# Shared-expert weights copied once into a contiguous DRAM scratch, and the weight fetches redirected to it

A Trainium2 kernel in raw Bass, reviewed for correctness before it was run.

## The reference

~~~python
import numpy as np
import jax
import jax.numpy as jnp
def _softmax(x, axis=-1):
    return jax.nn.softmax(x, axis=axis)
def _gelu(x):
    return jax.nn.gelu(x, approximate=True)
def _silu(x):
    return jax.nn.silu(x)
def _sigmoid(x):
    return jax.nn.sigmoid(x)
def _layernorm(x, axis=-1, eps=1e-05):
    m = jnp.mean(x, axis=axis, keepdims=True)
    v = jnp.var(x, axis=axis, keepdims=True)
    return (x - m) / jnp.sqrt(v + eps)
def _scatter_add(tgt, idx, src, axis=0):
    return tgt.at[idx].add(src)
def _segment_sum(src, seg, n):
    return jax.ops.segment_sum(src, seg, n)
kernel_name = 'mk_flamingo_gated_d1_seqx_r4_1a95cb'
def setup_inputs(seed: int=0):
    np.random.seed(seed)
    _w = jnp.asarray
    def _rec_inputs():
        import jax
        import jax.numpy as jnp
        _rk = jax.random.key(seed)
        x = -0.0003929 + 0.9999 * jax.random.normal(jax.random.fold_in(_rk, 1), (8, 100, 512), jnp.float32)
        _lenS = 100 - jax.random.randint(jax.random.fold_in(_rk, 7), (8,), 0, max(1, 100 // 4) + 1, jnp.int32)
        _lenS2 = 361 - jax.random.randint(jax.random.fold_in(_rk, 8), (8,), 0, max(1, 361 // 4) + 1, jnp.int32)
        _ctx_1024P = jax.random.normal(jax.random.fold_in(_rk, 11), (8, 16, 256), jnp.float32)
        _ctx_1024c = jax.random.dirichlet(jax.random.fold_in(_rk, 511), 0.3 * jnp.ones((16,), jnp.float32), (8, 361))
        _ctx_1024t = jnp.einsum('bsk,bkd->bsd', _ctx_1024c, _ctx_1024P)
        _ctx_1024t = _ctx_1024t * jax.lax.rsqrt(jnp.mean(jnp.square(_ctx_1024t)) + 1e-12) * 0.953939
        ctx_1024 = -0.000494167 + 1.00018 * (_ctx_1024t + 0.3 * jax.random.normal(jax.random.fold_in(_rk, 611), (8, 361, 256), jnp.float32))
        _validS = jnp.arange(100)[None, :] < _lenS[:, None]
        _validS2 = jnp.arange(361)[None, :] < _lenS2[:, None]
        _causal = jnp.tril(jnp.ones((100, 100), dtype=bool))
        mask_BxS2_bf1 = jnp.ones((8, 361), dtype=bool)
        _g = jax.random.normal(jax.random.fold_in(_rk, 9001), (2, 1), jnp.float32)
        _g = jnp.sign(_g) * jnp.maximum(jnp.abs(_g), 1.0) + (_g == 0) * 1.0
        g_xattn = _g[0]
        g_ffn = _g[1]
        return (x, ctx_1024, mask_BxS2_bf1, g_xattn, g_ffn)
    x, ctx_1024, mask_BxS2_bf1, g_xattn, g_ffn = _rec_inputs()
    def _L0_xattn_setup():
        import jax, jax.numpy as jnp
        import numpy as np
        N_HEADS = 16
        N_KV_HEADS = 8
        HEAD_DIM = 128
        D_TEXT = 512
        D_VISION = 256
        GROUPS = N_HEADS // N_KV_HEADS
        key = jax.random.key(seed)
        ks = jax.random.split(key, 6)
        B, T_text, T_vis = (4, 512, 144)
        text_hidden = jax.random.normal(ks[0], (B, T_text, D_TEXT), dtype=jnp.float32)
        vision_tokens = jax.random.normal(ks[1], (B, T_vis, D_VISION), dtype=jnp.float32)
        vision_mask = jnp.ones((B, T_vis), dtype=bool)
        s = 0.02
        Wq = jax.random.normal(ks[2], (D_TEXT, N_HEADS * HEAD_DIM), dtype=jnp.float32) * s
        Wk = jax.random.normal(ks[3], (D_VISION, N_KV_HEADS * HEAD_DIM), dtype=jnp.float32) * s
        Wv = jax.random.normal(ks[4], (D_VISION, N_KV_HEADS * HEAD_DIM), dtype=jnp.float32) * s
        Wo = jax.random.normal(ks[5], (N_HEADS * HEAD_DIM, D_TEXT), dtype=jnp.float32) * s
        return {'text_hidden': text_hidden, 'vision_tokens': vision_tokens, 'vision_mask': vision_mask, 'Wq': Wq, 'Wk': Wk, 'Wv': Wv, 'Wo': Wo}
    _L0_xattn_all = _L0_xattn_setup()
    _L0_xattn_in = {k: v for k, v in _L0_xattn_all.items() if k in ('Wq', 'Wk', 'Wv', 'Wo')}
    del _L0_xattn_all
    def _L0_ffn_setup():
        import jax, jax.numpy as jnp
        import numpy as np
        HID = 512
        N_HEADS = 16
        N_KV = 16
        HEAD_DIM = HID // N_HEADS
        N_EXP = 8
        TOP_K = 2
        MOE_I = 352
        SH_I = 1408
        EPS = 1e-06
        ROPE_THETA = 1000000.0
        def _rms(x, w):
            v = jnp.mean(jnp.square(x), axis=-1, keepdims=True)
            return x * jax.lax.rsqrt(v + EPS) * w
        def _rope(q, k):
            S, D = (q.shape[1], q.shape[-1])
            inv = 1.0 / ROPE_THETA ** (jnp.arange(0, D, 2, dtype=jnp.float32) / D)
            freqs = jnp.arange(S, dtype=jnp.float32)[:, None] * inv[None, :]
            emb = jnp.concatenate([freqs, freqs], axis=-1)
            cos = jnp.cos(emb)[None, :, None, :]
            sin = jnp.sin(emb)[None, :, None, :]
            def rot(t):
                t1, t2 = (t[..., :D // 2], t[..., D // 2:])
                return jnp.concatenate([-t2, t1], axis=-1)
            return (q * cos + rot(q) * sin, k * cos + rot(k) * sin)
        key = jax.random.key(seed)
        ks = jax.random.split(key, 20)
        s = 0.02
        d = {'x': jax.random.normal(ks[0], (2, 256, HID), jnp.float32), 'w_ln1': jnp.ones((HID,), jnp.float32), 'wq': jax.random.normal(ks[1], (HID, N_HEADS * HEAD_DIM), jnp.float32) * s, 'bq': jnp.zeros((N_HEADS * HEAD_DIM,), jnp.float32), 'wk': jax.random.normal(ks[2], (HID, N_KV * HEAD_DIM), jnp.float32) * s, 'bk': jnp.zeros((N_KV * HEAD_DIM,), jnp.float32), 'wv': jax.random.normal(ks[3], (HID, N_KV * HEAD_DIM), jnp.float32) * s, 'bv': jnp.zeros((N_KV * HEAD_DIM,), jnp.float32), 'wo': jax.random.normal(ks[4], (N_HEADS * HEAD_DIM, HID), jnp.float32) * s, 'w_ln2': jnp.ones((HID,), jnp.float32), 'w_router': jax.random.normal(ks[5], (HID, N_EXP), jnp.float32) * s, 'w_gate_e': jax.random.normal(ks[6], (N_EXP, HID, MOE_I), jnp.float32) * s, 'w_up_e': jax.random.normal(ks[7], (N_EXP, HID, MOE_I), jnp.float32) * s, 'w_down_e': jax.random.normal(ks[8], (N_EXP, MOE_I, HID), jnp.float32) * s, 'w_sh_gate': jax.random.normal(ks[9], (HID, SH_I), jnp.float32) * s, 'w_sh_up': jax.random.normal(ks[10], (HID, SH_I), jnp.float32) * s, 'w_sh_down': jax.random.normal(ks[11], (SH_I, HID), jnp.float32) * s, 'w_sh_eg': jax.random.normal(ks[12], (HID, 1), jnp.float32) * s}
        return d
    _L0_ffn_all = _L0_ffn_setup()
    _L0_ffn_in = {k: v for k, v in _L0_ffn_all.items() if k in ('w_ln1', 'wq', 'bq', 'wk', 'bk', 'wv', 'bv', 'wo', 'w_ln2', 'w_router', 'w_gate_e', 'w_up_e', 'w_down_e', 'w_sh_gate', 'w_sh_up', 'w_sh_down', 'w_sh_eg')}
    del _L0_ffn_all
    return {'x': x, 'ctx_1024': ctx_1024, 'mask_BxS2_bf1': mask_BxS2_bf1, 'g_xattn': g_xattn, 'g_ffn': g_ffn, 'L0_xattn_Wq': _L0_xattn_in['Wq'], 'L0_xattn_Wk': _L0_xattn_in['Wk'], 'L0_xattn_Wv': _L0_xattn_in['Wv'], 'L0_xattn_Wo': _L0_xattn_in['Wo'], 'L0_ffn_w_ln1': _L0_ffn_in['w_ln1'], 'L0_ffn_wq': _L0_ffn_in['wq'], 'L0_ffn_bq': _L0_ffn_in['bq'], 'L0_ffn_wk': _L0_ffn_in['wk'], 'L0_ffn_bk': _L0_ffn_in['bk'], 'L0_ffn_wv': _L0_ffn_in['wv'], 'L0_ffn_bv': _L0_ffn_in['bv'], 'L0_ffn_wo': _L0_ffn_in['wo'], 'L0_ffn_w_ln2': _L0_ffn_in['w_ln2'], 'L0_ffn_w_router': _L0_ffn_in['w_router'], 'L0_ffn_w_gate_e': _L0_ffn_in['w_gate_e'], 'L0_ffn_w_up_e': _L0_ffn_in['w_up_e'], 'L0_ffn_w_down_e': _L0_ffn_in['w_down_e'], 'L0_ffn_w_sh_gate': _L0_ffn_in['w_sh_gate'], 'L0_ffn_w_sh_up': _L0_ffn_in['w_sh_up'], 'L0_ffn_w_sh_down': _L0_ffn_in['w_sh_down'], 'L0_ffn_w_sh_eg': _L0_ffn_in['w_sh_eg']}
def reference(x, ctx_1024, mask_BxS2_bf1, g_xattn, g_ffn, L0_xattn_Wq, L0_xattn_Wk, L0_xattn_Wv, L0_xattn_Wo, L0_ffn_w_ln1, L0_ffn_wq, L0_ffn_bq, L0_ffn_wk, L0_ffn_bk, L0_ffn_wv, L0_ffn_bv, L0_ffn_wo, L0_ffn_w_ln2, L0_ffn_w_router, L0_ffn_w_gate_e, L0_ffn_w_up_e, L0_ffn_w_down_e, L0_ffn_w_sh_gate, L0_ffn_w_sh_up, L0_ffn_w_sh_down, L0_ffn_w_sh_eg):
    import jax
    import jax.numpy as jnp
    def _L0_xattn_ref(text_hidden, vision_tokens, vision_mask, Wq, Wk, Wv, Wo):
        import jax, jax.numpy as jnp
        import numpy as np
        N_HEADS = 16
        N_KV_HEADS = 8
        HEAD_DIM = 128
        D_TEXT = 512
        D_VISION = 256
        GROUPS = N_HEADS // N_KV_HEADS
        B, T_text, _ = text_hidden.shape
        T_vis = vision_tokens.shape[1]
        scale = jnp.float32(np.sqrt(HEAD_DIM))
        q = (text_hidden @ Wq).reshape(B, T_text, N_HEADS, HEAD_DIM).transpose(0, 2, 1, 3)
        k = (vision_tokens @ Wk).reshape(B, T_vis, N_KV_HEADS, HEAD_DIM).transpose(0, 2, 1, 3)
        v = (vision_tokens @ Wv).reshape(B, T_vis, N_KV_HEADS, HEAD_DIM).transpose(0, 2, 1, 3)
        k = jnp.repeat(k, GROUPS, axis=1)
        v = jnp.repeat(v, GROUPS, axis=1)
        scores = jnp.einsum('bhtd,bhsd->bhts', q, k) / scale
        mask = vision_mask[:, None, None, :]
        scores = jnp.where(mask, scores, -jnp.inf)
        attn = jax.nn.softmax(scores, axis=-1)
        attn = jnp.nan_to_num(attn, nan=0.0)
        out = jnp.einsum('bhts,bhsd->bhtd', attn, v)
        out = out.transpose(0, 2, 1, 3).reshape(B, T_text, N_HEADS * HEAD_DIM)
        return out @ Wo
    def _L0_ffn_ref(x, w_ln1, wq, bq, wk, bk, wv, bv, wo, w_ln2, w_router, w_gate_e, w_up_e, w_down_e, w_sh_gate, w_sh_up, w_sh_down, w_sh_eg):
        import jax, jax.numpy as jnp
        import numpy as np
        HID = 512
        N_HEADS = 16
        N_KV = 16
        HEAD_DIM = HID // N_HEADS
        N_EXP = 8
        TOP_K = 2
        MOE_I = 352
        SH_I = 1408
        EPS = 1e-06
        ROPE_THETA = 1000000.0
        def _rms(x, w):
            v = jnp.mean(jnp.square(x), axis=-1, keepdims=True)
            return x * jax.lax.rsqrt(v + EPS) * w
        def _rope(q, k):
            S, D = (q.shape[1], q.shape[-1])
            inv = 1.0 / ROPE_THETA ** (jnp.arange(0, D, 2, dtype=jnp.float32) / D)
            freqs = jnp.arange(S, dtype=jnp.float32)[:, None] * inv[None, :]
            emb = jnp.concatenate([freqs, freqs], axis=-1)
            cos = jnp.cos(emb)[None, :, None, :]
            sin = jnp.sin(emb)[None, :, None, :]
            def rot(t):
                t1, t2 = (t[..., :D // 2], t[..., D // 2:])
                return jnp.concatenate([-t2, t1], axis=-1)
            return (q * cos + rot(q) * sin, k * cos + rot(k) * sin)
        B, S, H = x.shape
        h = _rms(x, w_ln1)
        q = (h @ wq + bq).reshape(B, S, N_HEADS, HEAD_DIM)
        k = (h @ wk + bk).reshape(B, S, N_KV, HEAD_DIM)
        v = (h @ wv + bv).reshape(B, S, N_KV, HEAD_DIM)
        q, k = _rope(q, k)
        rep = N_HEADS // N_KV
        if rep > 1:
            k = jnp.repeat(k, rep, axis=2)
            v = jnp.repeat(v, rep, axis=2)
        scores = jnp.einsum('bqhd,bkhd->bhqk', q, k) * HEAD_DIM ** (-0.5)
        causal = jnp.tril(jnp.ones((S, S), bool))
        scores = jnp.where(causal[None, None], scores, jnp.finfo(scores.dtype).min)
        attn = jax.nn.softmax(scores, axis=-1)
        ctx = jnp.einsum('bhqk,bkhd->bqhd', attn, v).reshape(B, S, N_HEADS * HEAD_DIM)
        x = x + ctx @ wo
        h = _rms(x, w_ln2).reshape(B * S, H)
        logits = h @ w_router
        probs = jax.nn.softmax(logits, axis=-1)
        top_w, top_i = jax.lax.top_k(probs, TOP_K)
        combine = jnp.sum(jax.nn.one_hot(top_i, N_EXP, dtype=h.dtype) * top_w[..., None], axis=1)
        g = jnp.einsum('th,ehi->eti', h, w_gate_e)
        u = jnp.einsum('th,ehi->eti', h, w_up_e)
        y = jnp.einsum('eti,eih->eth', jax.nn.silu(g) * u, w_down_e)
        routed = jnp.einsum('eth,te->th', y, combine)
        sh = jax.nn.silu(h @ w_sh_gate) * (h @ w_sh_up) @ w_sh_down
        sh = sh * jax.nn.sigmoid(h @ w_sh_eg)
        x = x + (routed + sh).reshape(B, S, H)
        return x
    x = x + jnp.tanh(g_xattn[0]) * _L0_xattn_ref(_layernorm(x, axis=-1), ctx_1024, mask_BxS2_bf1, L0_xattn_Wq, L0_xattn_Wk, L0_xattn_Wv, L0_xattn_Wo)
    x = x + jnp.tanh(g_ffn[0]) * _L0_ffn_ref(_layernorm(x, axis=-1), L0_ffn_w_ln1, L0_ffn_wq, L0_ffn_bq, L0_ffn_wk, L0_ffn_bk, L0_ffn_wv, L0_ffn_bv, L0_ffn_wo, L0_ffn_w_ln2, L0_ffn_w_router, L0_ffn_w_gate_e, L0_ffn_w_up_e, L0_ffn_w_down_e, L0_ffn_w_sh_gate, L0_ffn_w_sh_up, L0_ffn_w_sh_down, L0_ffn_w_sh_eg)
    return x
_drawn_inputs = setup_inputs
def setup_inputs(seed=0):
    import zlib
    import numpy as np
    out = dict(_drawn_inputs(seed))
    spreads = {'L0_ffn_w_ln1': (1.0, 0.2),
     'L0_ffn_bq': (0.0, 0.479),
     'L0_ffn_bk': (0.0, 0.8),
     'L0_ffn_bv': (0.0, 0.1),
     'L0_ffn_w_ln2': (1.0, 0.2)}
    factors = {'L0_xattn_Wq': 6.956, 'L0_xattn_Wk': 6.616}
    for name, (base, spread) in spreads.items():
        noise = np.random.default_rng([zlib.crc32(name.encode()), seed]).standard_normal(out[name].shape)
        drawn = base * np.exp(spread * noise) if base else spread * noise
        out[name] = jnp.asarray(drawn.astype(out[name].dtype))
    for name, factor in factors.items():
        out[name] = (out[name] * factor).astype(out[name].dtype)
    return out
~~~

## The kernel before

This version passed the check below.

Parts that the change does not touch are left out, as marked.

~~~python
from contextlib import ExitStack
from itertools import chain
import numpy as np
import concourse.bass as bass
from concourse import mybir
F = mybir.dt.float32
R = mybir.dt.float32r
BF = mybir.dt.bfloat16
U8 = mybir.dt.uint8
U32 = mybir.dt.uint32
I32 = mybir.dt.int32
ALU = mybir.AluOpType
ACT = mybir.ActivationFunctionType
AX = mybir.AxisListType.X
B, T, D = 8, 100, 512
S, C = 361, 256
SP = 362
NH, NKV, HD = 16, 8, 128
FH, FD = 16, 32
NE, EI = 8, 352
HB = 4
HT = HB * T
TT = B * T
KD = D // 128
CH = [(0, 128), (128, 128), (256, S - 256)]
NJ = 11
NB = 20
NP = 7
EC = [(0, 128), (128, 128), (256, EI - 256)]
XROWS = 2600
XW = D + NE + 1
TROWS = TT + 128
NS = HB * NKV
BIG = 2.0 ** 100
SB_START = 16512
SB_END = 229344
XS = float(1.0 / np.sqrt(np.float32(HD)))
FS = float(FD) ** -0.5
CONST = {"zero": 1, "eps": 3, "pad": 7, "causal": 10, "router": 11, "numbers": 19, "orders": 25, "split": 27}
ROUTE = {"order": 2, ("sg", 0): 5, "picks": 6, ("sg", 1): 8, "pad": 10, "eid": 11, "pos": 12, "idx": 13, "mine": 14}
SWAP = [(i + 16) % 32 for i in range(32)]
WO_AT = (NS - 6, NS, NS + 1, NS + 2)
AHEAD = {"x": 3, "f": 4, "e": 4}
SLOTS = {"x": 4, "f": 6, "e": 6}
class Region:
    def __init__(self, nc, start, end=SB_END):
        self.nc, self.at, self.end = nc, start, end
    def place(self, name, shape, dt=F):
        n = int(np.prod(shape[1:])) * {F: 4, R: 4, BF: 2, U8: 1, U32: 4, I32: 4}[dt]
        t = self.nc.alloc_sbuf_tensor_at(name, shape, dt, offset=self.at)
        self.at += (n + 31) // 32 * 32
        assert self.at <= self.end, (name, self.at, self.end)
        return t
    def ring(self, name, n, shape, dt=F):
        return [self.place(f"{name}{i}", shape, dt) for i in range(n)]
class Waiter:
    def __init__(self, eng):
        self.eng, self.met = eng, {}
    def wait_ge(self, semaphore, value):
        if self.met.get(id(semaphore), 0) < value:
            self.met[id(semaphore)] = value
            self.eng.wait_ge(semaphore, value)
def f32(ap):
    return ap.bitcast(F)
ROOT_TABLE = "natural_log_exp_and_others"
def steps_head():
    yield ("x_stat", 0, 0)
    yield ("x_stat", 0, 1)
    yield ("x_norm", 0, 0)
    yield ("x_stat", 0, 2)
    yield ("x_norm", 0, 1)
    yield ("x_stat", 0, 3)
    yield ("x_turn", 0, 0)
    yield ("fetch_x",)
    yield ("x_norm", 0, 2)
    yield ("x_turn", 0, 1)
    yield ("fetch_x",)
    yield ("x_norm", 0, 3)
    yield ("x_turn", 0, 2)
    yield ("fetch_x",)
    yield ("x_turn", 0, 3)
    yield ("ctx", 0)
    for n in range(2):
        yield ("fetch_x",)
        yield ("q", 0, n)
    yield ("constants",)
    for c in range(8):
        yield ("kv", c)
        yield ("fetch_x",)
        yield ("q", 0, 2 + c)
        if c in (3, 6):
            yield ("ct", c // 4)
            yield ("ctx", c // 4 + 1)
    yield ("causal",)
    for b in range(B):
        yield ("any", b)
        if b % 2:
            yield ("fetch_x",)
            yield ("q", 0, 10 + b // 2)
    for n in (14, 15):
        yield ("fetch_x",)
        yield ("q", 0, n)
    yield ("tanh",)
def wo_groups(half):
    return [[("fetch_x",), ("wo", half, u, f)] for u in range(1, 4) for f in range(KD)]
def norm_groups(half):
    out = []
    for i in range(HB + 2):
        out.append(([("x_stat", half, i)] if i < HB else []) + ([("x_norm", half, i - 1)] if 1 <= i <= HB else [])
                   + ([("x_turn", half, i - 2)] if i >= 2 else []))
    return out
# ... lines 112 to 144 left out
def up_groups(j, h, late=False):
    first, second = [("fetch",), ("gate", j, h)], [("fetch",), ("up", j, h)]
    if j == 0:
        return [first, second]
    hidden = [("hidden", j - 1, h)]
    return [first, second[:1] + hidden + second[1:]] if late else [first + hidden, second]
def down_groups(h):
    out = [[("fetch",), ("down", h, f, c)] for f in range(KD) for c in range(3)]
    out[0].insert(0, ("hidden", NJ - 1, h))
    return out
def steps_routed(s1):
# ... lines 156 to 175 left out
def steps_ffn():
# ... lines 177 to 238 left out
    yield ("moe1",)
    s0 = [g for j in range(1, NJ) for g in up_groups(j, 0, j == 1)]
    ep = epilogue_groups(1)
    for _ in range(9):
# ... lines 243 to 255 left out
    yield from take(s0)
    s1 = [g for j in range(NJ) for g in up_groups(j, 1)] + down_groups(1)
    yield from take(s1, 4)
    yield ("xload", 0)
# ... lines 260 to 263 left out
    yield ("sums",)
    yield from take(s1, len(s1) - 3)
    for b in range(B):
        yield ("final", b)
# ... lines 268 to 270 left out
def attention_jobs(half):
    b0, last = half * HB, half * HB + HB - 1
    steps = [(b, g) for b in range(b0, b0 + HB) for g in range(NKV)]
    out = [("k", b0, g) for g in range(3)]
    for i, (b, g) in enumerate(steps):
        if i + 3 < NS:
            out.append(("k", *steps[i + 3]))
        if b == b0 and g < 3:
            out.append(("v", b, 0, g))
        if 3 <= g <= 5:
            out.append(("v", b, 1, g - 3))
        if g == 1 and b > b0:
            out.append(("v", b, 0, 2))
        if b < last and g >= 6:
            out.append(("v", b + 1, 0, g - 6))
        if g == 5 and b + 2 <= last:
            out += [("ct", b + 2, k) for k in range(2)]
    return out
class Plan:
    def __init__(self):
# ... lines 291 to 294 left out
        for jobs in self.jobs:
            for at, key in enumerate(jobs):
                self.job[key], self.job_bank[key] = n + 1, 2 + at % 3
                n += 1
            self.job_end.append(n)
        self.ffn = list(steps_ffn())
        self.weights()
        self.banks()
        self.gates()
    def weights(self):
# ... lines 305 to 314 left out
        for s in self.ffn:
            if s[0] == "qk":
                f.append(signal("pe_qk"))
            elif s[0] == "vrow":
                f.append(signal("pe_fv", HB))
            elif s[:2] == ("vbat", 0):
                f += [("pe_fv", 2 * 8 + HB)] * KD
            elif s[0] == "po":
                f.append(signal("pe_po"))
            elif s[0] in ("gate", "up", "down"):
                self.value[s] = signal({"gate": "pe_gate", "up": "pe_up", "down": "pe_d"}[s[0]])
                f.append(self.value[s])
            elif s[0] in ("eg", "eu"):
                e += [(s[0], s[1], n) for n in range(2)]
# ... lines 329 to 335 left out
        for step in chain(steps_head(), more, steps_mid(), more, self.ffn):
            if step[0] == "kv":
                raws.append(step)
            elif step[0] in ("fetch", "fetch_x"):
                stream = "f" if step[0] == "fetch" else "x"
                if at[stream] < len(self.unit_done[stream]):
                    raws.append((stream, at[stream]))
                    at[stream] += 1
        self.raw, self.hi, self.lo, self.raw_lo = {}, {}, {}, []
        n_f = len(f)
        on_dve = range(n_f - 46, n_f)
        pool = dve = 0
        for n, key in enumerate(raws):
            self.raw[key] = n
            if key[0] == "kv":
                self.raw_lo.append(("dve_kv", key[1] + 1))
                continue
            self.hi[key] = len(self.hi) + 1
            if key[0] == "f" and key[1] in on_dve:
                dve += 1
                self.lo[key] = ("dve_w", dve)
            else:
                pool += 1
                self.lo[key] = ("pool_w", pool)
            self.raw_lo.append(self.lo[key])
        self.part_hi, self.part_lo = [], []
        count = {}
        for what, _, n in self.parts:
            self.part_hi.append(signal("act_e"))
            self.part_lo.append(signal("pool_e" if n == 0 and what != "ed" else "dve_e"))
    def banks(self):
        empty = {6: ("dve_x1", 7), 7: ("dve_x1", 8)}
# ... lines 368 to 372 left out
        def use(key, gone):
            nonlocal n
            bank = ring[n % len(ring)]
            self.bank[key], self.bank_free[key] = bank, empty[bank]
            empty[bank] = gone
            n += 1
        for s in self.ffn:
# ... lines 380 to 393 left out
            elif s[0] == "moe1":
                empty |= {0: ("act_fe", 32), 1: ("act_fe", 32), 2: ("act_fe", 32), 5: ("act_fe", 32), 3: ("act_ft", 16), 4: ("dve_cx", 8)}
                n, ring = 0, list(range(8))
            elif s[0] == "gate":
                gone = signal("act_th")
                use(s, gone if s[2] else signal("dve_silu"))
            elif s[0] == "up":
                use(s, signal("dve_gu"))
            elif s[0] == "down" and s[3] == 0:
# ... lines 403 to 417 left out
    def gates(self):
        self.tile = {}
        for s in self.ffn:
            if s[0] == "gate":
                self.tile[s[1:]] = len(self.tile)
def flamingo_kernel(nc, x, ctx_in, mask, g_x, g_f, Wq, Wk, Wv, Wo, w_ln1, wq, b_q, wk, b_k, wv, b_v, wo,
                    w_ln2, w_router, w_gate, w_up, w_down, sh_gate, sh_up, sh_down, sh_eg,
                    c_id, c_causal, c_cos, c_sin, s_x1, s_comb, out):
    top = ExitStack()
    plan = Plan()
    handles = {}
    def sem(name):
        if name not in handles:
            handles[name] = top.enter_context(nc.semaphore(name))
        return handles[name]
    banks = [top.enter_context(nc.psum_tensor(f"bank{i}", [128, 512], F)) for i in range(8)]
    P_ = Region(nc, SB_START)
# ... lines 435 to 457 left out
    Z = P_.place("Z", [T, B, D])
# ... lines 459 to 471 left out
    A_ = Region(nc, work0)
# ... lines 473 to 477 left out
    for i in range(2):
        PTh.append(A_.place(f"PTh{i}", [128, 3, 2 * T], R))
        PTl.append(A_.place(f"PTl{i}", [128, 3, 2 * T], R))
    SC = A_.ring("SC", 3, [T, 2, S])
    mx = A_.ring("mx", 3, [T, 4, 2])
    C_ = Region(nc, work0)
    YT = C_.place("YT", [128, KD, HT])
    XR = C_.place("XR", [T, HB, D])
    X = C_.place("X", [T, HB, D])
    XTh = C_.place("XTh", [128, KD, HT], R)
    XTl = C_.place("XTl", [128, KD, HT], R)
    F_ = Region(nc, ffn0, work0)
# ... lines 490 to 493 left out
    PQ = []
    for h in range(2):
# ... lines 496 to 500 left out
        if h == 0:
            PQ = F_.ring("PQ", 2, [128, 3, HT])
# ... lines 503 to 507 left out
    WR = F_.place("WR", [128, KD, 10])
    WRh = F_.place("WRh", [128, KD, 10], R)
    WRl = F_.place("WRl", [128, KD, 10], R)
    L = F_.place("L", [T, HB, 10])
# ... lines 512 to 517 left out
    LT = F_.place("LT", [10, HT])
# ... lines 519 to 530 left out
    mine = F_.place("mine", [T, B, NE])
    posf = F_.place("posf", [T, 2, B])
    idx = F_.place("idx", [T, 2, B], U32)
    weight = F_.place("weight", [128, NB])
    target = F_.place("target", [128, NB], U32)
    spot = F_.place("spot", [128, 1])
    io20 = F_.place("io20", [128, NB, NE])
    past = F_.place("past", [128, NB, NE])
    eidf = F_.place("eidf", [128, NB])
    eid = F_.place("eid", [128, NB], I32)
    E_ = Region(nc, work0 + 4 * (KD * HT + HB * D))
    ln1b = E_.place("ln1b", [T, D])
    HR = E_.ring("HR", 3, [T, XW])
    ring["f"] = E_.ring("wf", 6, [128, 2, 4, 128], R)
    y1 = E_.at
    PF = E_.ring("PF", 4, [T, 4, T])
    PTf = E_.ring("PTf", 6, [T, 4, T])
    YTf = Region(nc, work0).place("YTf", [128, KD, HT])
    H2 = Region(nc, ffn0, mid0)
    H2h, H2l = [None, None], [None, None]
    spare0 = H2.at
    H2h[0] = H2.place("H2h0", [128, KD, HT], R)
    H2h[1] = H2.place("H2h1", [128, KD, HT], R)
    spare1 = H2.at
    H2l[0] = H2.place("H2l0", [128, KD, HT], R)
    H2l[1] = H2.place("H2l1", [128, KD, HT], R)
    D0 = Region(nc, mid0, half1)
    HDh = D0.place("HDh", [128, NJ, HT], R)
    HDl = D0.place("HDl", [128, NJ, HT], R)
    TM = D0.ring("TM", 2, [128, HT])
    yo = D0.ring("yo", 2, [128, D])
    Y = Region(nc, work0 + 4 * KD * HT + 992).place("Y", [128, KD, HT])
    ring["e"] = Region(nc, half1, after1).ring("we", 6, [128, 2, 2 * EI], R)
    Q_ = Region(nc, y1)
    eraw = Q_.ring("eraw", 6, [128, 2 * EI])
    begun = Q_.place("begun", [128, NB, NE])
    metas = Q_.place("metas", [128, NB, NE + 1])
    S0 = Region(nc, spare0, spare0 + 4 * KD * HT)
    S1 = Region(nc, spare1, spare1 + 4 * KD * HT)
    XTeh = [S0.place("XTe0h", [128, KD, 128], R), S0.place("XTe1h", [128, KD, 128], R)]
    XTel = [S0.place("XTe0l", [128, KD, 128], R), S1.place("XTe1l", [128, KD, 128], R)]
    XB = S1.ring("XB", 2, [128, D])
    A2 = Region(nc, F_.at, work0 + 4 * KD * HT + 992)
    TE = A2.ring("TE", 2, [128, 3 * 128])
    ATh = A2.ring("ATh", 2, [128, 3, 128], R)
    ATl = A2.ring("ATl", 2, [128, 3, 128], R)
    sums = Region(nc, half1, after1).place("sums", [T, B, D])
    s_rows = nc.dram_tensor("s_rows", (XROWS, XW), F, kind="Internal").ap()
    s_sum = nc.dram_tensor("s_sum", (TROWS, D), F, kind="Internal").ap()
    def kpn(w):
        return w.rearrange("(k p) n -> p k n", p=128)
    def rows4(t):
        return t[:, :, :].rearrange("p a b -> p (a b)").rearrange("p (k n) -> p k n", k=2)
    def flat(t):
        return t.rearrange("p a b -> p (a b)")
    def by_batch(ap):
        return ap.rearrange("p (b t) -> p b t", t=T)
    wo_v = Wo.rearrange("(n p) f -> p n f", p=128)
    expert_in = {"eg": w_gate.rearrange("e (p k) n -> e p k n", k=KD), "eu": w_up.rearrange("e (p k) n -> e p k n", k=KD)}
    def x_source(u):
        at = u % 32
        if at < NH:
            return [(lambda t: t[:, :, :], kpn(Wq)[:, :, at * 128:(at + 1) * 128])]
        k, f = divmod(at - NH, KD)
        return [(lambda t: t[:, :, :], wo_v[:, 4 * k:4 * k + 4, f * 128:(f + 1) * 128])]
    f_uses = []
    for s in plan.ffn:
        if s[0] in ("qk", "po"):
            w = (wq if s[2] < 4 else wk) if s[0] == "qk" else wo
            m = s[2] % 4
            f_uses.append([(lambda t: t[:, :, :], kpn(w)[:, :, m * 128:(m + 1) * 128])])
        elif s[0] == "vrow" or s[:2] == ("vbat", 0):
            for k in ([s[1]] if s[0] == "vrow" else range(KD)):
                f_uses.append([(lambda t: t[:, :, :].rearrange("p a b -> p (a b)"), wv[k * 128:(k + 1) * 128, :])])
        elif s[0] in ("gate", "up"):
            w, j = sh_gate if s[0] == "gate" else sh_up, s[1]
            f_uses.append([(lambda t: t[:, :, :], kpn(w)[:, :, j * 128:(j + 1) * 128])])
        elif s[0] == "down":
            _, h, f, c = s
            v = sh_down.rearrange("(j p) f -> p j f", p=128)[:, :, f * 128:(f + 1) * 128]
            a, n = ((0, 4), (4, 4), (8, 3))[c]
            f_uses.append([(lambda t, n=n: t[:, 0:n, :], v[:, a:a + n, :])])
    def source(stream, u):
        return x_source(u) if stream == "x" else f_uses[u]
    raw_total = [0] * 4
    raw_value = {}
    for key, r in sorted(plan.raw.items(), key=lambda kv: kv[1]):
        raw_total[r % 4] += 16 * (1 if key[0] == "kv" else len(source(*key)))
        raw_value[key] = raw_total[r % 4]
    n_units = {"x": 64, "f": len(f_uses), "e": len(plan.parts)}
    assert len(f_uses) == len(plan.unit_done["f"]), (len(f_uses), len(plan.unit_done["f"]))
    def weights(stream, u):
        return ring[stream][u % SLOTS[stream]]
    def part_shape(u):
        what, _, n = plan.parts[u]
        return (EC[n][1], D) if what == "ed" else (128, 2 * EI)
    row_slot = [(2 * B + b) % 3 for b in range(B)]
    rows_stored = [32 * sum(1 for a in range(b + 1) if row_slot[a] == row_slot[b]) for b in range(B)]
    score_bank = [banks[0], banks[1], banks[2], banks[5]]
    def batch_slice(b):
        return slice(b % HB * T, (b % HB + 1) * T)
    def step_index(b, g):
        return b * NKV + g
    def sync_program(eng):
        sp = Waiter(eng)
        fetched = {"x": 0, "f": 0, "e": 0}
        def load(key, pieces):
            r = plan.raw[key]
            if r >= 4:
                name, value = plan.raw_lo[r - 4]
                sp.wait_ge(sem(name), value)
            for view, src in pieces:
                eng.dma_start(view(raw[r % 4]), src).then_inc(sem(f"dma_raw{r % 4}"), 16)
        def fetch(stream):
            u = fetched[stream]
            if u < n_units[stream]:
                load((stream, u), source(stream, u))
                fetched[stream] = u + 1
        def key_value_weights(c):
            cs = slice(c % 4 * 256, (c % 4 + 1) * 256)
            load(("kv", c), [(rows4, kpn(Wk if c < 4 else Wv)[:, :, cs])])
        expert = {}
        asked = {"f": 0, "e": 0}
        def load_part():
            u = fetched["e"]
            if u == n_units["e"]:
                return
            fetched["e"] = u + 1
            what, i, n = plan.parts[u]
            if i not in expert:
                sp.wait_ge(sem("dve_route"), ROUTE["eid"])
                expert[i] = eng.value_load(eid[0:1, i:i + 1], min_val=0, max_val=NE - 1)
            if u >= SLOTS["e"]:
                name, value = plan.part_lo[u - SLOTS["e"]]
                sp.wait_ge(sem(name), value)
            else:
                sp.wait_ge(sem("pe_po"), 2 * KD)
            e = bass.ds(expert[i], 1)
            if what == "ed":
                o, rows = EC[n]
                dst, src = eraw[u % 6][0:rows, 0:D], w_down[e, o:o + rows, :].rearrange("e p n -> (e p) n")
            else:
                dst = eraw[u % 6][:, :].rearrange("p (k n) -> p k n", k=2)
                src = expert_in[what][e, :, 2 * n:2 * n + 2, :].rearrange("e p k n -> (e p) k n")
            eng.dma_start(dst, src).then_inc(sem(f"dma_er{u % 6}"), 16)
        def x_load_block(i):
            if i >= 2:
                return
            for b in range(B - 3, B):
                sp.wait_ge(sem(f"dma_sc{row_slot[b]}"), rows_stored[b])
            sp.wait_ge(sem("pe_up"), NJ)
            eng.dma_start(XB[i % 2][:, :], s_rows[i * 128:(i + 1) * 128, 0:D]).then_inc(sem(f"dma_xb{i % 2}"), 16)
        def store(b):
            if b < HB:
                sp.wait_ge(sem("dve_fin"), b + 1)
            else:
                sp.wait_ge(sem("dve_sr"), b + 1)
            eng.dma_start(out[b], Z[:, b, :]).then_inc(sem("dma_out"), 16)
        def zero_rows():
            sp.wait_ge(sem("pool_const"), CONST["zero"])
            v, z = s_rows.rearrange("(p r) d -> p (r d)", p=T), flat(Z[:, HB:B, :])
            n = XROWS // T * XW
            for o in range(0, n, HB * D):
                w = min(HB * D, n - o)
                eng.dma_start(v[:, o:o + w], z[:, 0:w]).then_inc(sem("dma_zero"), 16)
            eng.dma_start(s_sum[TT:TT + 64, :], Z[0:64, HB, :]).then_inc(sem("dma_zero"), 16)
            eng.dma_start(s_sum[TT + 64:TROWS, :], Z[0:64, HB, :]).then_inc(sem("dma_zero"), 16)
        for i in (1, 3):
            eng.dma_start(X[:, i, :], x[i]).then_inc(sem(f"dma_x{i}"), 16)
        for name, *a in steps_head():
            if name == "fetch_x":
                fetch("x")
            elif name == "kv":
                key_value_weights(*a)
        zero_rows()
        for _ in range(KD):
            fetch("x")
        for name, *a in steps_mid():
            if name == "fetch_x":
                fetch("x")
        for _ in range(KD):
            fetch("x")
        for name, *a in plan.ffn:
            if name == "fetch_x":
                fetch("x")
            elif name == "fetch":
                ahead = 3 if fetched["x"] == n_units["x"] else 1
                while fetched["f"] < min(asked["f"] + ahead, n_units["f"]):
                    fetch("f")
                asked["f"] += 1
            elif name == "fetch_e":
                while fetched["e"] < asked["e"] + 5 and fetched["e"] < n_units["e"]:
                    load_part()
                asked["e"] += 1
            elif name == "xload":
                x_load_block(*a)
            elif name == "srow" and a[0] == 1:
                if a[1] == 0:
                    for b in range(HB):
                        store(b)
                store(HB + a[1])
        sp.wait_ge(sem("dma_out"), 16 * B)
    def scalar_program(eng):
        act = Waiter(eng)
        fetched = {"x": 0, "f": 0, "e": 0}
        own = [0]
        def inverse_root(o, var, eps):
            own[0] += 1
            eng.activation(o, var, ACT.Ln, bias=eps).then_inc(sem("act_own"), 1)
            act.wait_ge(sem("act_own"), own[0])
            return eng.activation(o, o, ACT.Exp, scale=-0.5)
        def fetch(stream):
            u = fetched[stream]
            if u == n_units[stream]:
                return
            fetched[stream] = u + 1
            key = (stream, u)
            r = plan.raw[key]
            act.wait_ge(sem(f"dma_raw{r % 4}"), raw_value[key])
            if u >= SLOTS[stream]:
                name, value = plan.unit_done[stream][u - SLOTS[stream]]
                act.wait_ge(sem(name), value)
            eng.activation(weights(stream, u)[:, 0, :, :], raw[r % 4][:, :, :], ACT.Copy).then_inc(sem("act_w"), 1)
        def fetch_part():
            u = fetched["e"]
            if u == n_units["e"]:
                return
            fetched["e"] = u + 1
            if plan.part_hi[u][0] != "act_e":
                return
            rows, n = part_shape(u)
            act.wait_ge(sem(f"dma_er{u % 6}"), 16 * (u // 6 + 1))
            if u >= SLOTS["e"]:
                name, value = plan.unit_done["e"][u - SLOTS["e"]]
                act.wait_ge(sem(name), value)
            eng.activation(weights("e", u)[0:rows, 0, 0:n], eraw[u % 6][0:rows, 0:n], ACT.Copy).then_inc(sem("act_e"), 1)
        def key_value_weights(c):
            wh = WKh if c < 4 else WVh
            cs = slice(c % 4 * 256, (c % 4 + 1) * 256)
            r = plan.raw["kv", c]
            act.wait_ge(sem(f"dma_raw{r % 4}"), raw_value["kv", c])
            eng.activation(wh[:, :, cs], rows4(raw[r % 4]), ACT.Copy).then_inc(sem("act_kv"), 1)
        def x_load(half):
            for i in range(HB) if half else (0, 2):
                eng.dma_start(X[:, i, :], x[half * HB + i]).then_inc(sem(f"dma_x{i}"), 16)
        def x_root(half, i):
            b = half * HB + i
            act.wait_ge(sem("dve_var"), b + 1)
            act.wait_ge(sem("pool_const"), CONST["eps"])
            inverse_root(rs[:, b:b + 1], mv[:, b, 1:2], eps1[:, 0:1]).then_inc(sem("act_root"), 1)
        def x_turn(half, i):
            act.wait_ge(sem("pe_xt"), half * HB + i + 1)
# ... lines 783 to 819 left out
        def attention(half):
# ... lines 821 to 829 left out
            def v_tile(b, hv, c):
                j, n = plan.job["v", b, hv, c], CH[c][1]
                act.wait_ge(sem("pe_j"), j)
                if b > b0:
                    act.wait_ge(sem("pe_o"), step_index(b - 1, 4 * hv + 3) + 1)
                bank = banks[plan.job_bank["v", b, hv, c]]
                vs = slice(hv * 512, (hv + 1) * 512)
# ... lines 837 to 850 left out
            for i in range(NS + 3):
                live = i < NS
                b, g = steps[i] if live else (None, None)
                if 2 <= i <= NS + 1:
                    t = half * NS + i - 2
                    act.wait_ge(sem("pe_pt"), 2 * t + 1)
                    if t >= 2:
                        act.wait_ge(sem("pe_o"), t - 1)
                    eng.activation(flat(PTh[t % 2][:, 0:2, :]), banks[5][:, 0:4 * T], ACT.Copy).then_inc(sem("act_pt"), 1)
                    n = CH[2][1]
# ... lines 861 to 877 left out
                if i >= 3:
                    bo, go = steps[i - 3]
                    t = half * NS + i - 3
                    act.wait_ge(sem("pe_o"), t + 1)
                    src = banks[7][:, 0:2 * T].rearrange("p (h q) -> p h q", h=2)
                    eng.activation(QOh[:, 2 * go:2 * go + 2, batch_slice(bo)], src, ACT.Copy).then_inc(sem("act_o"), 1)
# ... lines 884 to 892 left out
        def xr_load(half):
            act.wait_ge(sem("pe_o"), NS * (half + 1))
            eng.dma_start(XR[:, :, :], x.rearrange("b t d -> t b d")[:, half * HB:(half + 1) * HB, :]).then_inc(sem("dma_xr"), 16)
        def wo_tile(half, u, f):
# ... lines 897 to 914 left out
        def ffn_constants():
# ... lines 916 to 918 left out
            act.wait_ge(sem("pool_const"), CONST["router"])
            eng.dma_start(WR[:, :, 0:NE], kpn(w_router)).then_inc(sem("dma_wr"), 16)
            eng.dma_start(WR[:, :, NE:NE + 1], kpn(sh_eg), allow_slow_non_contiguous=True).then_inc(sem("dma_wr"), 16)
        def qk(h, n):
            at = 8 * h + n
# ... lines 924 to 974 left out
        def esoft(h):
            act.wait_ge(sem("dve_pr"), h + 1)
            eng.activation(pr[:, :, :], pr[:, :, :], ACT.Exp).then_inc(sem("act_pe"), 1)
            eng.activation(L[:, :, NE:NE + 1], L[:, :, NE:NE + 1], ACT.Tanh, scale=0.5).then_inc(sem("act_sg"), 1)
        def gate(j, h):
            n = plan.tile[j, h]
            name, value = plan.value["gate", j, h]
            act.wait_ge(sem(name), value)
            if n >= 2:
                act.wait_ge(sem("dve_hd"), n - 1)
            bank = banks[plan.bank["gate", j, h]]
            if h:
                e = eng.activation(TM[n % 2][:, :], bank[:, 0:HT], ACT.Silu)
# ... lines 988 to 1062 left out
        for name, *a in steps_mid():
            if name == "x_load":
                act.wait_ge(sem("pe_o"), NS)
                x_load(*a)
            elif name == "xr":
# ... lines 1068 to 1087 left out
        for name, *a in plan.ffn:
# ... lines 1089 to 1092 left out
            elif name == "ln1":
                act.wait_ge(sem("pe_o"), 2 * NS)
                eng.dma_start(ln1b[:, :], bass.AP(w_ln1.tensor, 0, [[0, T], [1, D]])).then_inc(sem("dma_ln1"), 16)
            elif name == "xr":
# ... lines 1097 to 1126 left out
            elif name == "moe1":
                act.wait_ge(sem("pe_po"), 2 * KD)
            elif name == "gate":
                gate(*a)
            elif name == "hidden":
                hidden(*a)
# ... lines 1133 to 1146 left out
    def vector_program(eng):
# ... lines 1148 to 1313 left out
        def rope(h, n):
# ... lines 1315 to 1320 left out
            dve.wait_ge(sem("pool_cos"), at + 1)
            dst = QT[h] if n < 4 else KT[h]
            eng.tensor_tensor(dst[:, n % 4, :], p[:, 1, :], p[:, 2, :], ALU.add).then_inc(sem("dve_rope"), 1)
        def v_row(k):
            if k < KD - 1:
# ... lines 1326 to 1431 left out
        def rank():
# ... lines 1433 to 1450 left out
            dve.wait_ge(sem("dve_route"), ROUTE["pos"])
            for c, s in enumerate((sel1, sel2)):
                chained(eng.tensor_tensor(mine[:, :, :], pos[:, :, :], s[:, :, :], ALU.mult))
                chained(eng.tensor_reduce(posf[:, c, :], mine[:, :, :], AX, ALU.add))
# ... lines 1455 to 1468 left out
        def meta():
# ... lines 1470 to 1475 left out
            eng.tensor_reduce(weight[:, :], begun[:, :, :], AX, ALU.add).then_inc(sem("dve_meta"), 1)
        def gate(j, h):
            n = plan.tile[j, h]
            dve.wait_ge(sem("act_th"), n + 1)
            if h:
                return
            tm, bank = TM[n % 2][:, :], banks[plan.bank["gate", j, h]]
            stt(tm, tm, 1.0, bank[:, 0:HT], ALU.add, ALU.mult).then_inc(sem("dve_silu"), 1)
        def up(j, h):
            n = plan.tile[j, h]
            name, value = plan.value["up", j, h]
            dve.wait_ge(sem(name), value)
            if h == 0:
                dve.wait_ge(sem("dve_silu"), n + 1)
            tm, bank = TM[n % 2][:, :], banks[plan.bank["up", j, h]]
            eng.tensor_tensor(tm, bank[:, 0:HT], tm, ALU.mult).then_inc(sem("dve_gu"), 1)
        def hidden(j, h):
# ... lines 1493 to 1540 left out
        for name, *a in steps_mid():
            if name == "x_load":
                dve.wait_ge(sem("pe_o"), NS)
            elif name == "x_stat":
                x_stat(*a)
# ... lines 1546 to 1557 left out
        attention(1)
        dve.wait_ge(sem("pe_o"), 2 * NS)
        for name, *a in plan.ffn:
            if name == "fetch":
# ... lines 1562 to 1599 left out
            elif name == "moe1":
                dve.wait_ge(sem("pe_po"), 2 * KD)
            elif name == "gate":
                gate(*a)
            elif name == "up":
                up(*a)
            elif name == "hidden":
                hidden(*a)
# ... lines 1608 to 1627 left out
    def pool_program(eng):
# ... lines 1629 to 1696 left out
        def rows(b):
# ... lines 1698 to 1700 left out
            for c in range(2):
                eng.indirect_dma_start(s_rows, bass.IndirectOffsetOnAxis(ap=idx[:, c, b:b + 1], axis=0), HR[(2 * B + b) % 3][:, :],
                                       None).then_inc(sem(f"dma_sc{row_slot[b]}"), 16)
        def give(i):
# ... lines 1705 to 1707 left out
            if i:
                pool.wait_ge(sem("dma_add"), 16 * i)
            eng.indirect_dma_start(s_sum, bass.IndirectOffsetOnAxis(ap=target[:, i:i + 1], axis=0), yo[i % 2][:, :], None,
                                   compute_op=ALU.add).then_inc(sem("dma_add"), 16)
        def load_sums():
# ... lines 1713 to 1734 left out
        attention(1)
        pool.wait_ge(sem("pe_o"), 2 * NS)
        for name, *a in plan.ffn:
            if name == "fetch_x":
# ... lines 1739 to 1760 left out
    def tensor_program(eng):
# ... lines 1762 to 1798 left out
        def turn_context(b, k, bank):
            for c, (o, n) in enumerate(CH):
                e = eng.transpose(bank[:, o:o + n], craw[0:n, c, k * 128:(k + 1) * 128], ident[0:n, 0:n])
            return e
# ... lines 1803 to 1812 left out
        def attention(half):
# ... lines 1814 to 1853 left out
            for i in range(NS + 3):
# ... lines 1855 to 1866 left out
                if 2 <= i <= NS + 1:
# ... lines 1868 to 1871 left out
                    else:
                        pe.wait_ge(sem("dve_xt"), HB * (half + 1))
                        pe.wait_ge(sem("dve_ct"), 4 * (half + 1))
                    for c, (o, n) in enumerate(CH):
                        for h in range(2):
                            dst = banks[5][:, (2 * c + h) * T:(2 * c + h + 1) * T] if c < 2 else banks[6][0:n, h * T:(h + 1) * T]
                            e = eng.transpose(dst, SC[t % 3][:, h, o:o + n], ident[0:T, 0:T])
                        if c > 0:
                            e.then_inc(sem("pe_pt"), 1)
# ... lines 1881 to 1889 left out
                if i >= 3:
# ... lines 1891 to 1899 left out
                    ph, pl = PTh[t % 2], PTl[t % 2]
                    for c, (_, n) in enumerate(CH):
                        e = mm3(banks[7][:, 0:2 * T], Vh[0:n, c, gs], Vl[0:n, c, gs], ph[0:n, c, :], pl[0:n, c, :],
                                c == 0, c == 2)
                    e.then_inc(sem("pe_o"), 1)
                if live:
                    if b < last and g >= 6:
# ... lines 1907 to 1973 left out
        def v_batch(i):
# ... lines 1975 to 1979 left out
            pe.wait_ge(sem("dve_ht"), B)
            for k, ((name, value), w) in enumerate(v_units):
                pe.wait_ge(sem(name), value)
                e = mm3(bank[0:T, :], HTh[1][:, k, ts], HTl[1][:, k, ts], flat(w[:, 0, :, :]), flat(w[:, 1, :, :]),
# ... lines 1984 to 2072 left out
        def gate_up(name, j, h):
# ... lines 2074 to 2076 left out
            for k in range(KD):
                e = mm3(bank[:, 0:HT], w[:, 0, k, :], w[:, 1, k, :], H2h[h][:, k, :], H2l[h][:, k, :], k == 0, k == KD - 1)
            e.then_inc(sem("pe_gate" if name == "gate" else "pe_up"), 1)
        def down(h, f, c):
            w = unit("f")
# ... lines 2082 to 2084 left out
            for jj in range(n):
                j = a + jj
                pe.wait_ge(sem("dve_hd"), plan.tile[j, h] + 1)
                e = mm3(bank[:, 0:HT], w[:, 0, jj, :], w[:, 1, jj, :], HDh[:, j, :], HDl[:, j, :], j == 0, j == NJ - 1)
            e.then_inc(sem("pe_d"), 1)
        def rank():
# ... lines 2091 to 2096 left out
            for b in range(B - 1):
                later = B - 1 - b
                src = picks[:, b:b + 1, :].broadcast_to([T, later, NE])
                dst = bank[0:T, (b + 1) * NE:n].rearrange("p (b e) -> p b e", e=NE)
                e = mm(dst, ones[:, 0:T], src, False, b == B - 2)
            e.then_inc(sem("pe_rank"), 1)
        def part():
# ... lines 2104 to 2131 left out
        def expert_down(i):
            bank = free_bank(("ed", i))
            pe.wait_ge(sem("dve_ea"), i + 1)
            for c, (_, n) in enumerate(EC):
                w = part()
                e = mm3(bank[:, :], ATh[i % 2][0:n, c, :], ATl[i % 2][0:n, c, :], w[0:n, 0, 0:D], w[0:n, 1, 0:D], c == 0, c == 2)
# ... lines 2138 to 2165 left out
        for name, *a in plan.ffn:
# ... lines 2167 to 2188 left out
            elif name == "esoft":
                esoft(*a)
            elif name in ("gate", "up"):
                gate_up(name, *a)
            elif name == "down":
# ... lines 2194 to 2223 left out
_INS = ['x', 'ctx_1024', 'mask_BxS2_bf1', 'g_xattn', 'g_ffn', 'L0_xattn_Wq', 'L0_xattn_Wk', 'L0_xattn_Wv',
# ... lines 2225 to 2227 left out
def _constants():
# ... lines 2229 to 2236 left out
    return {'c_id': ident, 'c_causal': causal, 'c_cos': np.ascontiguousarray(np.tile(cos, (4, 1))),
            'c_sin': np.ascontiguousarray(np.tile(sin, (4, 1)))}
def kernel(**inputs):
# ... lines 2240 to 2245 left out
    for name in _INS:
# ... lines 2247 to 2250 left out
        args.append(nc.dram_tensor(f"in_{name}_dram", a.shape, _mybir.dt.from_np(a.dtype), kind="ExternalInput").ap())
    for name, a in _constants().items():
        arrays[f"in_{name}_dram"] = a
        args.append(nc.dram_tensor(f"in_{name}_dram", a.shape, _mybir.dt.from_np(a.dtype), kind="ExternalInput").ap())
    for name, shape in (("s_x1", (B, T, D)), ("s_comb", (2, NE + 1, HT))):
        args.append(nc.dram_tensor(name, shape, F, kind="Internal").ap())
    args.append(nc.dram_tensor("out_0_dram", (B, T, D), F, kind="ExternalOutput").ap())
# ... lines 2258 to 2261 left out
~~~

## The change

The shared expert's gate, up and down weights are read twice, once per half of the batch, and each 128-partition unit used to be gathered from rows of 512 bytes. The change lays the 34 units out once in a DRAM scratch `s_unit`, in the order in which a raw buffer holds them, so that a later fetch reads one contiguous run per partition. The copies go DRAM to DRAM on the sync queue early in the first attention half, at most three in flight. The sync program waits for all of them before its first feed-forward fetch.

~~~diff
--- before.py
+++ after.py
@@ -39,8 +39,9 @@
 CONST = {"zero": 1, "eps": 3, "pad": 7, "causal": 10, "router": 11, "numbers": 19, "orders": 25, "split": 27}
 ROUTE = {"order": 2, ("sg", 0): 5, "picks": 6, ("sg", 1): 8, "pad": 10, "eid": 11, "pos": 12, "idx": 13, "mine": 14}
 SWAP = [(i + 16) % 32 for i in range(32)]
 WO_AT = (NS - 6, NS, NS + 1, NS + 2)
+DOWN_ROWS = ((0, 4), (4, 4), (8, 3))
 AHEAD = {"x": 3, "f": 4, "e": 4}
 SLOTS = {"x": 4, "f": 6, "e": 6}
 class Region:
     def __init__(self, nc, start, end=SB_END):
@@ -592,8 +593,17 @@
         if at < NH:
             return [(lambda t: t[:, :, :], kpn(Wq)[:, :, at * 128:(at + 1) * 128])]
         k, f = divmod(at - NH, KD)
         return [(lambda t: t[:, :, :], wo_v[:, 4 * k:4 * k + 4, f * 128:(f + 1) * 128])]
+    s_unit = nc.dram_tensor("s_unit", (2 * NJ + 3 * KD, 128, 4, 128), F, kind="Internal").ap()
+    unit_parts = []
+    for j in range(NJ):
+        for w in (sh_gate, sh_up):
+            unit_parts.append((s_unit[len(unit_parts)], kpn(w)[:, :, j * 128:(j + 1) * 128]))
+    for f in range(KD):
+        for a, n in DOWN_ROWS:
+            v = sh_down.rearrange("(j p) f -> p j f", p=128)[:, a:a + n, f * 128:(f + 1) * 128]
+            unit_parts.append((s_unit[len(unit_parts), :, 0:n, :], v))
     f_uses = []
     for s in plan.ffn:
         if s[0] in ("qk", "po"):
             w = (wq if s[2] < 4 else wk) if s[0] == "qk" else wo
@@ -602,15 +612,13 @@
         elif s[0] == "vrow" or s[:2] == ("vbat", 0):
             for k in ([s[1]] if s[0] == "vrow" else range(KD)):
                 f_uses.append([(lambda t: t[:, :, :].rearrange("p a b -> p (a b)"), wv[k * 128:(k + 1) * 128, :])])
         elif s[0] in ("gate", "up"):
-            w, j = sh_gate if s[0] == "gate" else sh_up, s[1]
-            f_uses.append([(lambda t: t[:, :, :], kpn(w)[:, :, j * 128:(j + 1) * 128])])
+            f_uses.append([(lambda t: t[:, :, :], s_unit[2 * s[1] + (s[0] == "up")])])
         elif s[0] == "down":
             _, h, f, c = s
-            v = sh_down.rearrange("(j p) f -> p j f", p=128)[:, :, f * 128:(f + 1) * 128]
-            a, n = ((0, 4), (4, 4), (8, 3))[c]
-            f_uses.append([(lambda t, n=n: t[:, 0:n, :], v[:, a:a + n, :])])
+            a, n = DOWN_ROWS[c]
+            f_uses.append([(lambda t, n=n: t[:, 0:n, :], s_unit[2 * NJ + 3 * f + c, :, 0:n, :])])
     def source(stream, u):
         return x_source(u) if stream == "x" else f_uses[u]
     raw_total = [0] * 4
     raw_value = {}
@@ -694,8 +702,14 @@
                 w = min(HB * D, n - o)
                 eng.dma_start(v[:, o:o + w], z[:, 0:w]).then_inc(sem("dma_zero"), 16)
             eng.dma_start(s_sum[TT:TT + 64, :], Z[0:64, HB, :]).then_inc(sem("dma_zero"), 16)
             eng.dma_start(s_sum[TT + 64:TROWS, :], Z[0:64, HB, :]).then_inc(sem("dma_zero"), 16)
+        def lay_out_units():
+            sp.wait_ge(sem("pe_o"), 2)
+            for n, (dst, src) in enumerate(unit_parts):
+                if n >= 3:
+                    sp.wait_ge(sem(f"dma_unit{n % 3}"), 16 * (n // 3))
+                eng.dma_start(dst, src).then_inc(sem(f"dma_unit{n % 3}"), 16)
         for i in (1, 3):
             eng.dma_start(X[:, i, :], x[i]).then_inc(sem(f"dma_x{i}"), 16)
         for name, *a in steps_head():
             if name == "fetch_x":
@@ -704,8 +718,9 @@
                 key_value_weights(*a)
         zero_rows()
         for _ in range(KD):
             fetch("x")
+        lay_out_units()
         for name, *a in steps_mid():
             if name == "fetch_x":
                 fetch("x")
         for _ in range(KD):
@@ -713,8 +728,10 @@
         for name, *a in plan.ffn:
             if name == "fetch_x":
                 fetch("x")
             elif name == "fetch":
+                for i in range(3):
+                    sp.wait_ge(sem(f"dma_unit{i}"), 16 * len(range(i, len(unit_parts), 3)))
                 ahead = 3 if fetched["x"] == n_units["x"] else 1
                 while fetched["f"] < min(asked["f"] + ahead, n_units["f"]):
                     fetch("f")
                 asked["f"] += 1
~~~

## The check

The check is the build for the chip, then a run in the instruction-level simulator with its race detector on. The run must end, and the outputs must be finite and agree with the reference within bounds. The ways it can end:

A. it passes
B. a data race: two accesses to the same memory (SBUF, PSUM or DRAM) that nothing orders, a PSUM bank conflict among them
C. a semaphore race: a wait that different increments can meet, or an increment or clear that is not ordered with a wait and can change what the wait sees
D. deadlock or hang: instructions wait on each other for ever, whether the build finds the cycle, the simulator stops, or the run times out
E. NaN or inf turns up in an output or on the way
F. wrong values: finite, but they differ from the reference by more than the check allows
G. a read of memory that was never written or still holds another tile's data, or an access out of bounds
H. the build refuses the kernel: no space, an operand or instruction that the hardware rules do not allow, or a check of the builder such as low-precision accumulation
I. the chip stops the program with an error

## The review, before the run

**`s_unit`, written then read (DRAM).** The only writer is `lay_out_units`, on SP. The only readers are `load(("f", u), ...)` calls, also on SP and reached only through the `fetch` branch of the `plan.ffn` loop. The Trainium skill's page "DMA: Bandwidth & Descriptors" says that sharing a queue does not order two DMAs, so the completion wait has to carry this.

The wait is `sp.wait_ge(sem(f"dma_unit{i}"), 16 * len(range(i, len(unit_parts), 3)))` for i = 0, 1, 2. There are 2·11 + 3·4 = 34 units. Residue 0 has 12 of them (0..33), and residues 1 and 2 have 11 each. The waits are 192, 176 and 176, which equal the total increments, so every copy has landed. `Waiter` drops the repeats on later fetches. No `f` load is issued in the head or the middle section, so none escapes the wait.

**Semaphore counts inside the copy loop.** Before copy n ≥ 3 the code waits for `16 * (n // 3)` on `dma_unit{n % 3}`. At n = 3 that is 16 on semaphore 0, and at n = 33 it is 176, after eleven earlier copies. Each semaphore therefore has at most one DMA in flight, and no partial count from a later copy can satisfy a wait. The names are new and shared with nothing.

**Deadlock.** This deserves the closest look, because SP now blocks on `pe_o >= 2` in the middle of its stream.
- PE reaches the second `pe_o` at i = 4 of `attention(0)`.
- The head issues 19 `fetch_x`, and `for _ in range(KD): fetch("x")` brings that to 23 before `lay_out_units`.
- Wq takes units 0–15. The first attention's four Wo tiles take units 16–19, at steps 31 to 34. All are loaded or issued before SP blocks.
- Loads 19–22 need raw buffers freed by units 15–18, whose conversions belong to the head.
- `zero_rows` also precedes the block. No other SP load falls between the old and new positions that attention would need by step 4.
- The copy waits depend on DMAs alone. Later `steps_mid` fetches are only delayed.

**Indices.** `unit_parts` appends gate then up for each j, so a unit's index is 2j + (0 or 1). The reader uses `s_unit[2 * s[1] + (s[0] == "up")]` with `s = (name, j, h)`. Down units follow in f-major, c-minor order from 22, and the reader uses `2 * NJ + 3 * f + c`. Both halves h read the same unit, which is correct because the weights do not depend on h.

**Shapes and unwritten bytes.** Source and destination are both `[128, 4, 128]`, or `[128, n, 128]` for down. With n = 3 only rows 0:3 are written, and the read is also `0:n`, so the unwritten fourth row of `s_unit` is never touched. ACT converts the whole raw tile as before, and that tile's fourth row holds older SBUF data exactly as in the passing version.

**Raw counts.** Every entry of `f_uses` still has one piece, so `raw_total` and `raw_value` are unchanged. The raw buffer reuse waits in `load` are untouched.

**Build.** The scratch is created like `s_rows`. The last dimension is contiguous on both sides, with 512-byte runs in the source. 512 rows per copy is far from the 65,535 descriptor limit. A DRAM-to-DRAM copy is a plain HWDGE transfer with no cast. Three more semaphores are needed; the total is not visible in full, but the listed names fall below the 256 on the core, of which some are reserved. The loop names `w, j, f, a, n, v` match names the neighbouring `f_uses` loop already assigned, and no lambda captures them late.

**Numerics.** The copy is fp32 to fp32, so the loaded bits are identical.

Least trusted place: the SP block on `pe_o` in `lay_out_units`, since parts of the attention code are not shown. Next is the builder's balancing of the DRAM-to-DRAM access patterns.

A 91%, B 2%, C 1%, D 2%, E 0.5%, F 1%, G 0.5%, H 1.5%, I 0.5%

Forecast: A.

## The result

The version passed the check. It also gave the right result on a Trainium2 chip.

## An earlier try

An earlier version of this change failed with a semaphore race:

~~~text
SemaphoreRace: SP (I-303) waits for semaphore $111 dma_unit >= 16, which can be met by SP (I-299) (incremented it to 16) and also by SP (I-301) (incremented it to 48): on hardware the wait may pass after either.
~~~

From that version to this one:

~~~diff
--- before.py
+++ after.py
@@ -701,20 +701,20 @@
             for o in range(0, n, HB * D):
                 w = min(HB * D, n - o)
                 eng.dma_start(v[:, o:o + w], z[:, 0:w]).then_inc(sem("dma_zero"), 16)
             eng.dma_start(s_sum[TT:TT + 64, :], Z[0:64, HB, :]).then_inc(sem("dma_zero"), 16)
             eng.dma_start(s_sum[TT + 64:TROWS, :], Z[0:64, HB, :]).then_inc(sem("dma_zero"), 16)
         def lay_out_units():
             sp.wait_ge(sem("pe_o"), 2)
             for n, (dst, src) in enumerate(unit_parts):
                 if n >= 3:
-                    sp.wait_ge(sem("dma_unit"), 16 * (n - 2))
-                eng.dma_start(dst, src).then_inc(sem("dma_unit"), 16)
+                    sp.wait_ge(sem(f"dma_unit{n % 3}"), 16 * (n // 3))
+                eng.dma_start(dst, src).then_inc(sem(f"dma_unit{n % 3}"), 16)
         for i in (1, 3):
             eng.dma_start(X[:, i, :], x[i]).then_inc(sem(f"dma_x{i}"), 16)
         for name, *a in steps_head():
             if name == "fetch_x":
                 fetch("x")
             elif name == "kv":
                 key_value_weights(*a)
         zero_rows()
         for _ in range(KD):
@@ -723,19 +723,20 @@
         for name, *a in steps_mid():
             if name == "fetch_x":
                 fetch("x")
         for _ in range(KD):
             fetch("x")
         for name, *a in plan.ffn:
             if name == "fetch_x":
                 fetch("x")
             elif name == "fetch":
-                sp.wait_ge(sem("dma_unit"), 16 * len(unit_parts))
+                for i in range(3):
+                    sp.wait_ge(sem(f"dma_unit{i}"), 16 * len(range(i, len(unit_parts), 3)))
                 ahead = 3 if fetched["x"] == n_units["x"] else 1
                 while fetched["f"] < min(asked["f"] + ahead, n_units["f"]):
                     fetch("f")
                 asked["f"] += 1
             elif name == "fetch_e":
                 while fetched["e"] < asked["e"] + 5 and fetched["e"] < n_units["e"]:
                     load_part()
                 asked["e"] += 1
             elif name == "xload":
~~~

## Which parts matter

Each of these was run through the same check:

- the change without its part at lines 717 to 717 (from `ahead = 3 if fetched["x"] == n_units["x"] else 1`) of the kernel before: passed the check

## Why

**The copies in flight.** `lay_out_units` keeps up to three DRAM-to-DRAM copies going, and what makes its waits sound is `sem(f"dma_unit{n % 3}")`. Copy n ≥ 3 waits for `16 * (n // 3)` on the semaphore of its own residue. At n = 3 that is 16 on `dma_unit0`, and only copy 0 has ever been issued with that semaphore. At n = 33 it is 176, after the eleven copies 0, 3, …, 30. The wait always equals the full total of the earlier copies of that residue, so one semaphore has at most one copy in flight.

The earlier try decides this point. It used one `dma_unit` and waited for `16 * (n - 2)`. At n = 3 that was 16, with copies 0, 1 and 2 all able to supply it. The detector refused exactly that: the wait "can be met by SP (I-299) (incremented it to 16) and also by SP (I-301) (incremented it to 48)". Splitting the semaphore, with the final wait split to match, is the whole difference between the two versions.

**Copies before loads.** `f` units are loaded only in the `fetch` branch of SP's `plan.ffn` loop, after waits of 192, 176 and 176. With 34 units, the residues hold 12, 11 and 11 copies, so these waits cover every copy.

The run without this wait also passed, so the check does not depend on it. Part of the reason can be counted. The loop's own waits at n = 3 to 33 already cover copies 0 to 30. Only 31, 32 and 33 remain, which are `22 + 3 * f + c` for f = 3, the last down units of a half. They are first loaded long after they are issued. Yet with the wait removed, no line waits for the counts that those three add: the semaphores are new, and only this change names them. Why the detector accepted that is not settled. The Trainium skill's DMA page says that a shared queue does not order a read after an earlier DMA's write, so the completion wait is still what the page asks for with these three.

**No deadlock.** In SP's order, 19 `fetch_x` of the head, `zero_rows` and four more fetches stand before `sp.wait_ge(sem("pe_o"), 2)`. That puts x units 0 to 22 in front of the block. PE makes its second `pe_o` at i = 4 of `attention(0)`. The Wo tiles of that attention start at step 31 and use units 16 to 19, so PE needs no load from behind the block to get there. A wait for a count that needed unit 23 or later would have closed a cycle (not run).

**Layout.** `unit_parts` appends gate and up for each j, then down by f and c. The readers use `2 * s[1] + (s[0] == "up")` and `2 * NJ + 3 * f + c`, the same order. For the short down unit, writer and reader both take `0:n` with n = 3 from `DOWN_ROWS`. Reading all four rows would have read DRAM that was never written (not run). Each entry of `f_uses` still has one piece, so `raw_value` is unchanged. The copy itself is fp32 to fp32.

## On a chip

This version also gave the right result on a Trainium2 chip, as stated with the result. The pass without the final wait says nothing about a chip: the Trainium skill's page on DMA does not let queue order stand in for a completion wait, and no chip run of that variant is shown.

## The review in hindsight

The forecast was right. The step that decided it was the count per residue, ending in "Each semaphore therefore has at most one DMA in flight, and no partial count from a later copy can satisfy a wait". That is the point on which the earlier try failed.

The first paragraph's "so the completion wait has to carry this" is right, and the waits it counts do cover all 34 units. What it leaves out is that the loop's waits already cover copies 0 to 30, so the final wait adds only the last three. The run without it passed, so for this check it was not what kept the version alive. On a chip it still is a stated guarantee for those three.

## What to carry to other kernels

When several DMAs are in flight and a wait is for only some of them, give each in-flight slot its own semaphore, and make each wait equal the full total issued on that semaphore so far. A wait for part of the total on one shared semaphore, with later DMAs issued on it before the earlier ones were waited for, can be met by a later DMA, and the detector refused that here. For a scratch that is written and then reloaded on one queue, list which copies the throttling waits already cover and wait for the remaining ones before the first load. A passing check without that wait does not show that it is unnecessary.
